# A change to a kernel

A Trainium2 kernel in raw Bass. Each change is traced through the code before it is run; then its result is given, and at the end why.

## The inputs

From the reference program:

~~~python
kernel_name = 'mk_adj_resnorm_d4_adj_64_3a7f29'
~~~

The reference program's inputs, by name, type and shape:

~~~text
x: float32 [3327, 64]
adj: float32 [3327, 3327]
L0_gnn_W: float32 [2, 128, 64]
L1_gnn_t: float32 [1]
L2_gnn_weight: float32 [64, 64]
L2_gnn_bias: float32 [64]
L3_gnn_W: float32 [64, 64]
L3_gnn_Theta: float32 [64, 64]
L3_gnn_Wq: float32 [64, 64]
L3_gnn_bq: float32 [64]
L3_gnn_Wv: float32 [64, 64]
L3_gnn_bv: float32 [64]
~~~

## The kernel

This version passes the check below. Parts that the changes do not touch are left out, as marked.

~~~python
from contextlib import ExitStack
import concourse.bass as bass
import numpy as np
from concourse import mybir
F32 = mybir.dt.float32
# ... lines 6 to 11 stand in the diff
RMAX = bass.bass_isa.ReduceOp.max
RADD = bass.bass_isa.ReduceOp.add
N = 3327
D = 64
P = 128
NB = (N + P - 1) // P
NP = NB * P
HALF = NP // 2
HB = NB // 2
RING = 4
EARLY_RING = 8
BANK = 512
HALF_CHUNKS = [(o, min(BANK, HALF - o)) for o in range(0, HALF, BANK)]
QUART = HALF // 2
QUART_CHUNKS = [(o, min(BANK, QUART - o)) for o in range(0, QUART, BANK)]
PIECE = HALF // 4
# ... lines 28 to 37 left out
PASSES = [("hop0", NB), ("hop1", NB), ("ode", NB), ("decay0", NB), ("decay1", NB)]
for _it in range(2):
    PASSES += [(f"{s}{_it}", NB) for s in ("edge", "att", "cos", "down", "up")]
BASE = {}
_n = 0
for _name, _count in PASSES:
    BASE[_name] = _n
    _n += _count
# ... lines 46 to 52 stand in the diff
    for name, _ in PASSES:
        if BASE[name] >= EARLY:
            return places
        places[name] = order, tuple(loads)
        for m in range(EARLY_RING if name in RESIDENT else 0, NB):
            loads[order[m % EARLY_RING]] += 1
        order = [order[m % EARLY_RING] for m in range(NB - EARLY_RING, NB)]
# ... lines 60 to 67 stand in the diff
    return ((0, 2), (1, 2), (2, 5), (0, 3))[c] if k % 2 == 0 else ((1, 3), (2, 3), (0, 3), (1, 3))[c]
def thresholds(it):
    base = THETA0 + (1.0 - np.exp(-LAM * it)) * (THETA_MAX - THETA0)
    return float(base), float(min(base, 0.8)), float(min(base, 0.7))
def build_program(nc, adj, adj_t, x_nodes, early_weights, late_weights, rows, bq, consts, decay_consts, x_kept, out):
    ctx = ExitStack()
    with ctx:
        def sb(name, cols, dt):
            return ctx.enter_context(nc.sbuf_tensor(name, [P, cols], dt))
        def sem(name):
            return ctx.enter_context(nc.semaphore(name))
# ... lines 79 to 85 stand in the diff
        col_rows = pairs[:, HALF:HALF + 2 * BANK]
        xw = sb("xw", NB * D, F32)
        cur = sb("cur", NB * D, F32)
        hats = sb("hats", NP + HALF, F32)
        hat_left, hat_right = hats[:, 0:NP], hats[:, NP:NP + HALF]
        early_b, late_b, decay_b = (hats[:, i * HALF:(i + 1) * HALF].bitcast(BF16) for i in range(3))
# ... lines 92 to 97 left out
        scr_a = work(NB * D)
# ... lines 99 to 104 left out
        early_slots = slots + [arena[:, NB * NP // 4 - i * NP:NB * NP // 4 - (i - 1) * NP]
                               for i in range(1, EARLY_RING - RING + 1)]
        support3 = query.bitcast(BF16)[:, 0:NB * 3 * D]
        nbr = [pairs[:, HALF + i * QUART:HALF + (i + 1) * QUART].bitcast(BF16) for i in range(4)]
        decay = [pairs[:, HALF + (4 + i) * QUART:HALF + (5 + i) * QUART] for i in range(2)]
        tri = decay_b[:, 0:P]
# ... lines 111 to 117 stand in the diff
             for i, n in enumerate(names)}
        rowt = sb("rowt", 2 * D + 1, F32)
        decay_bias, value_bias, query_bias = rowt[:, 0:D], rowt[:, D:2 * D], rowt[:, 2 * D:2 * D + 1]
        cst = sb("cst", 2 * P + 2 * NB, F32)
        ident, twice = cst[:, 0:P], cst[:, P:2 * P]
        real, not_real = cst[:, 2 * P:2 * P + NB], cst[:, 2 * P + NB:2 * P + 2 * NB]
        ident_b = sb("ident_b", P, BF16)
# ... lines 125 to 127 left out
        stat = sb("stat", 2 * D, F32)
# ... lines 129 to 137 left out
        cut = sb("cut", 2, F32)
        eps_t = sb("eps_t", 1, F32)
        ps = ctx.enter_context(nc.psum_tensor("ps", [P, 8 * BANK], F32))
        def bank(b, cols=BANK, at=0):
            return ps[:, b * BANK + at:b * BANK + at + cols]
        def by_half(t):
            return t.rearrange("p (h b d) -> p h b d", h=2, d=D)
        def node_psum(first):
            return ps[:, first * BANK:first * BANK + NB * D].rearrange("p (b h d) -> p h b d", h=2, d=D)
        def per_node(t):
            return t.unsqueeze(2).to_broadcast([P, NB, D])
        def per_node4(t):
            return t.rearrange("p (h b) -> p h b", h=2).unsqueeze(3).to_broadcast([P, 2, HB, D])
        def per_feature4(t):
            return t.unsqueeze(1).unsqueeze(1).to_broadcast([P, 2, HB, D])
        def pieces3(t, c):
# ... lines 154 to 162 stand in the diff
        const_loaded = sem("const_loaded")
        x_loaded = sem("x_loaded")
        late_loaded = sem("late_loaded")
        consts_made = sem("consts_made")
        consts_cast = sem("consts_cast")
        evac_act = sem("evac_act")
        evac_dve = sem("evac_dve")
        folded = sem("folded")
# ... lines 171 to 174 left out
        dve_chain = sem("dve_chain")
# ... lines 176 to 204 left out
        piece_read = sem("piece_read")
        negmax_ready = sem("negmax_ready")
        exp_done = sem("exp_done")
        rz_ready = sem("rz_ready")
        row_cut = sem("row_cut")
        pruned = sem("pruned")
        product_free = sem("product_free")
# ... lines 212 to 220 left out
        norm_rt = sem("norm_rt")
        deg_sq = sem("deg_sq")
        deg_rt = sem("deg_rt")
# ... lines 224 to 231 stand in the diff
        block = ctx.enter_context(nc.Block())
        def ring_of(name):
            return EARLY_RING if BASE[name] < EARLY else RING
        def each_block(eng, body, ring=RING):
            head = NB % ring
            for k in range(head):
                body(k, 0)
            with eng.Fori(0, NB // ring) as i:
                for k in range(head, head + ring):
                    body(k, i)
        def place_of(name, k):
            if BASE[name] < EARLY:
# ... lines 244 to 251 stand in the diff
            return slot
        def slot_of(name, k):
            return place_of(name, k)[0]
        def products_of(name):
            return att_prod if name.startswith("att") else prod
        @block.sync
        def _(sp):
            sp.dma_start(xw[:, :], x_nodes).then_inc(x_loaded, 16)
            def early_constants():
                sp.dma_start(cst[:, :], consts).then_inc(const_loaded, 16)
                sp.dma_start(early_wt, early_weights).then_inc(const_loaded, 16)
            def late_constants():
                sp.dma_start(wt[:, :], late_weights).then_inc(late_loaded, 16)
                sp.dma_start(rowt[:, 0:2 * D], rows).then_inc(late_loaded, 16)
                sp.dma_start(rowt[:, 2 * D:2 * D + 1], bq).then_inc(late_loaded, 16)
                sp.dma_start(query[:, 0:2 * P], decay_consts).then_inc(late_loaded, 16)
            def stream(name, source, quarter=None):
                ring = ring_of(name)
                down_rows = quarter is not None or name in DESCENDING
                def load(k, i):
                    n = BASE[name] + k
# ... lines 273 to 279 stand in the diff
                    else:
                        src = source[bass.ds(row, P), :].rearrange("p (h n) -> p h n", h=2)
                        src = src[:, :, quarter * QUART:(quarter + 1) * QUART]
                        dst = slot[:, 0:2 * QUART].rearrange("p (h n) -> p h n", h=2)
                    sp.dma_start(dst, src).then_inc(loaded, 16)
                if name == "hop0":
                    for k in range(NB % ring):
                        load(k, 0)
                    early_constants()
                    with sp.Fori(0, NB // ring) as i:
                        for k in range(NB % ring, NB % ring + ring):
                            load(k, i)
                    late_constants()
                    return
                if name not in RESIDENT:
                    each_block(sp, load, ring)
                    return
                head = NB % ring
                for k in range(head):
                    load(ring + k, 0)
# ... lines 300 to 324 stand in the diff
        @block.gpsimd
        def _(pool):
            pool.memset(zeros_b[:, :], 0.0).then_inc(consts_made, 1)
# ... lines 328 to 331 left out
            def feed(name, source):
                ring = ring_of(name)
                def copy(k, i):
                    pool.wait_ge(block_done, i * ring + (BASE[name] + k + EARLY_RING - 1))
                    at = i * (-ring * D) + (NB - 1 - k) * D if name in DESCENDING else i * (ring * D) + k * D
                    pool.tensor_copy(stat[:, k % 2 * D:(k % 2 + 1) * D], source[:, bass.ds(at, D)])\
                        .then_inc(stat_ready, 1)
                each_block(pool, copy, ring)
            def feed_decay(q):
                def copy(k, i):
                    pool.wait_ge(decay_used, i * EARLY_RING + (q * NB + k + 3))
                    at = i * (-EARLY_RING * 3 * D) + (NB - 1 - k) * 3 * D
                    pool.tensor_copy(stat3[k % 2], support3[:, bass.ds(at, 3 * D)]).then_inc(stat_ready, 1)
# ... lines 345 to 358 left out
            pool.tensor_tensor(blocks3(scr_b), blocks3(cur[:, :]), decay_bias.unsqueeze(1).to_broadcast([P, NB, D]),
                               ALU.add).then_inc(biased, 1)
            pool.wait_ge(support_ready, 1)
# ... lines 362 to 398 stand in the diff
                        for h in range(2):
                            last = mm(ps[h * D:(h + 1) * D, o:o + w], s, slot[:, h * HALF + o:h * HALF + o + w],
                                      start=k == 0)
                    last.then_inc(block_done, 1)
# ... lines 403 to 415 stand in the diff
                return to_nodes(agg_f, right, first, also)
            def to_nodes(left, right, first, also=None):
                for b in range(HB):
                    o = ps[:, first * BANK + b * P:first * BANK + (b + 1) * P]
                    last = mm(o, left[:, b * P:(b + 1) * P], right, stop=also is None)
                    if also is not None:
                        last = mm(o, xt[:, b * P:(b + 1) * P], also, start=False)
                return last
            def to_features(source, first):
                for b in range(HB):
                    for h in range(2):
                        last = mm(ps[h * D:(h + 1) * D, first * BANK + b * P:first * BANK + (b + 1) * P],
                                  source[:, (h * HB + b) * D:(h * HB + b + 1) * D], ident)
                return last
            def on_both_partition_halves(left, right, h, first):
                for o, w in HALF_CHUNKS:
                    last = mm(bank(first, w, o), left[h * D:(h + 1) * D, :], right[h * D:(h + 1) * D, o:o + w])
# ... lines 433 to 504 left out
            fold(3, ident, first=0).then_inc(folded, 1)
            def product(name, left, right):
# ... lines 507 to 510 left out
                def piece(k, c):
# ... lines 512 to 514 left out
                    pe.wait_ge(piece_read, (g * NB + k) * 4 + c + 1 - ago + 5)
                    for h, side in enumerate((LO, HI)):
                        last = mm(bank(2 * buf + h, PIECE), left[side, k * P:(k + 1) * P],
                                  right[side, c * PIECE:(c + 1) * PIECE])
                    last.then_inc(piece_ready, 1)
                def columns(k):
                    if sums:
# ... lines 522 to 528 stand in the diff
                        w = min(w, N - o)
                        m = s.shape[1]
                        last = mm(ps[32 * r:32 * r + m, (6 + c // 4) * BANK:(6 + c // 4) * BANK + w], s,
                                  moving[:, o:o + w], start=False)
                    last.then_inc(product_free if sums else block_done, 1)
# ... lines 534 to 559 left out
                for t in range(8):
                    last = pe.transpose(ps[:, 6 * BANK + t * P:6 * BANK + (t + 1) * P], col_rows[:, t * P:(t + 1) * P],
                                        ident)
                last.then_inc(colsum_t, 1)
            for it in range(2):
# ... lines 565 to 567 left out
                to_nodes(xt, W["value_w"], 0).then_inc(value_psum, 1)
                pe.wait_ge(value_ready, it + 1)
                def between(k, it=it):
                    if k == 1:
                        on_both_partition_halves(W["query_w"], xt, 0, 4).then_inc(query_half, 1)
                    elif k == 5:
                        pe.wait_ge(query_f32, 2 * it + 1)
                        on_both_partition_halves(W["query_w"], xt, 1, 4).then_inc(query_half, 1)
                    elif k == 9:
                        pe.wait_ge(query_f32, 2 * it + 2)
                        to_nodes(xt, W["hyper_w"], 4).then_inc(proj_psum, 1)
                    elif k == 13:
                        pe.wait_ge(proj_read, it + 1)
                        pe.wait_ge(hat_ready, it + 1)
                        to_features(scr_b, 4).then_inc(hat_psum, 1)
                    elif k == 16:
                        pe.wait_ge(hat_copied, 3 * it + 1)
                        on_both_partition_halves(twice, hat_right, 0, 4).then_inc(hat_psum, 1)
# ... lines 586 to 594 stand in the diff
                    pe.wait_ge(diagonal_ready, 2 * it + h + 1)
                    for o, w in HALF_CHUNKS:
                        last = mm(ps[h * D:(h + 1) * D, o:o + w], ones_b[:, 0:D],
# ... lines 598 to 639 stand in the diff
                act.wait_ge(block_done, EARLY_RING + n_done)
                act.activation(agg_f[:, 0:2 * BANK], ps[:, 0:2 * BANK], ACT.Copy).then_inc(evac_act, 1)
            def features(r, first=0):
                act.wait_ge(xt_psum, r + 1)
                act.activation(xt[:, 0:2 * BANK], bank(first, 2 * BANK), ACT.Copy).then_inc(xt_act, 1)
            def root(dst, src, ready, n, done, bias=0.0):
                act.wait_ge(ready, n)
                act.activation(dst, src, ACT.Sqrt, bias=bias).then_inc(done, 1)
            lns = [0]
            def layernorm_root():
                for h in range(2):
                    act.wait_ge(centred, 2 * lns[0] + h + 1)
                    act.activation(scr_b[:, h * HB * D:(h + 1) * HB * D],
                                   scr_a[:, h * HB * D:(h + 1) * HB * D], ACT.Square).then_inc(squared, 1)
# ... lines 654 to 658 left out
            act.wait_ge(folded, 1)
# ... lines 660 to 668 left out
            for q in range(2):
                def relu(k, i, q=q):
                    act.wait_ge(decay_used, i * EARLY_RING + (q * NB + k + 3))
                    for c, (o, w) in enumerate(QUART_CHUNKS):
                        act.wait_ge(tri_done, i * (4 * EARLY_RING) + (4 * (q * NB + k) + 2 * c + 1))
                        dst = decay[k % 2].bitcast(I16)[:, o:o + w]
                        act.activation(dst, bank(c, w), ACT.Relu).then_inc(relu_act, 1)
                each_block(act, relu, EARLY_RING)
            act.wait_ge(decay_used, 4 + 2 * NB)
            act.activation(agg_f[:, 0:QUART], bank(4, QUART), ACT.Copy).then_inc(evac_act, 1)
            layernorm_root()
            for it in range(2):
                features(3 + it)
                act.wait_ge(shift_ready, it + 1)
                for h in range(2):
                    act.wait_ge(query_half, 2 * it + h + 1)
                    act.activation(query[:, h * HALF:(h + 1) * HALF], bank(4, HALF), ACT.Identity,
                                   bias=tiny["query_shift"][:, :], scale=D ** -0.5).then_inc(query_f32, 1)
                root(small["structural"][:, :], small["imp"][:, :], struct_sq, it + 1, struct_done)
                root(small["norm"][:, :], small["rnorm"][:, :], norm_sq, it + 1, norm_rt)
                for n, dst in enumerate((hat_right, hat_left[:, 0:HALF], hat_left[:, HALF:NP])):
                    act.wait_ge(hat_psum, 3 * it + n + 1)
# ... lines 691 to 721 stand in the diff
        def _(dve):
            links = [0]
            def link(ins):
                links[0] += 1
                ins.then_inc(dve_chain, 1)
                dve.wait_ge(dve_chain, links[0])
            def evac(n_done, cols=HALF - 2 * BANK):
                dve.wait_ge(block_done, EARLY_RING + n_done)
                dve.tensor_copy(agg_f[:, 2 * BANK:HALF], ps[:, 2 * BANK:HALF]).then_inc(evac_dve, 1)
            def features(r, first=0):
                dve.wait_ge(xt_psum, r + 1)
                dve.tensor_copy(xt[:, 2 * BANK:HALF], bank(first, HALF - 2 * BANK, 2 * BANK)).then_inc(xt_dve, 1)
            lns = [0]
            def layernorm():
# ... lines 736 to 742 left out
                for h in range(2):
                    b = slice(h * HB, (h + 1) * HB)
                    dve.wait_ge(squared, 2 * lns[0] + h + 1)
                    last = dve.tensor_reduce(mean[:, b], q[:, b], axis=X, op=ALU.add)
# ... lines 747 to 790 left out
            for q in range(2):
                def relu(k, i, q=q):
                    for c, (o, w) in enumerate(QUART_CHUNKS):
                        dve.wait_ge(tri_done, i * (4 * EARLY_RING) + (4 * (q * NB + k) + 2 * c + 2))
                        dst = decay[k % 2].bitcast(I16)[:, QUART + o:QUART + o + w]
# ... lines 796 to 799 left out
                with dve.Fori(0, NB // EARLY_RING) as i:
                    for k in range(EARLY_RING):
                        dve.wait_ge(decay_used, i * EARLY_RING + (q * NB + k + 3))
# ... lines 803 to 808 left out
            dve.tensor_copy(agg_f[:, QUART:HALF], bank(6, QUART)).then_inc(evac_dve, 1)
            dve.wait_ge(folded, 4)
# ... lines 811 to 813 left out
            dve.tensor_scalar(cur[:, (NB - 1) * D:NB * D], cur[:, (NB - 1) * D:NB * D], real[:, NB - 1:NB], None,
                              ALU.mult).then_inc(x_ready, 1)
            def product_piece(name, k, c):
                g, bufs = PRODUCTS.index(name), products_of(name)
                if c == 0:
                    landed(dve, name, k, 0)
# ... lines 820 to 826 stand in the diff
                dve.tensor_tensor_reduce(out=pieces3(bufs[k % len(bufs)], c),
                                         in0=pieces_psum(piece_place(name, k, c)[0]),
                                         in1=pieces3(slot_of(name, k), c), scale=1.0, scalar=-3.0e38, op0=ALU.mult,
                                         op1=ALU.max, accum_out=max4[:, 4 * (k % 2) + c:4 * (k % 2) + c + 1])\
                    .then_inc(piece_read, 1)
            def product_max(name, k):
                g = PRODUCTS.index(name)
                dve.wait_ge(piece_read, (g * NB + k) * 4 + 4 + 5)
                b = k % len(products_of(name))
                dve.tensor_reduce(negmax[:, b:b + 1], max4[:, 4 * (k % 2):4 * (k % 2) + 4], axis=X, op=ALU.max,
                                  negate=True).then_inc(negmax_ready, 1)
                if name.startswith("att"):
                    dve.memset(gates[:, k % 2:k % 2 + 1], 0.0).then_inc(block_done, 1)
# ... lines 840 to 862 left out
            def column_sums(g, dst):
                dve.wait_ge(colsum_t, g + 1)
                for h, rows_, cols, at in ((0, (0, 4), 3, 0), (1, (0, 2), 3, 12), (1, (2, 4), 4, 18)):
                    v = bank(6 + h).rearrange("p (s r z) -> p r s z", r=4, z=32)[:, rows_[0]:rows_[1], 0:cols, 0]
                    o = dst[:, at:at + (rows_[1] - rows_[0]) * cols].rearrange("p (r s) -> p r s", s=cols)
                    last = dve.tensor_copy(o, v)
                return last
# ... lines 870 to 876 left out
            for it in range(2):
# ... lines 878 to 925 left out
                dve.tensor_tensor(hat_right[:, part], ps[:, part], hat_right[:, part], ALU.mult).then_inc(right_ready, 1)
                part = slice(2 * BANK, HALF)
                link(dve.tensor_tensor(hat_right[:, part], ps[:, part], hat_right[:, part], ALU.mult))
                dve.tensor_copy(hat_right[HI, HALF - 1:HALF], hat_right[HI, HALF - 2:HALF - 1]).then_inc(right_ready, 1)
                if it == 0:
                    dve.wait_ge(kept_read, 1)
                def cut_of(k):
                    dve.wait_ge(exp_done, (2 * it + 1) * NB + k + 1)
                    one = slice(k % 2, k % 2 + 1)
                    dve.scalar_tensor_tensor(out=cut[:, one], in0=rowsum[:, one], scalar=th_edge,
                                             in1=S["blocked"][:, k:k + 1], op0=ALU.mult, op1=ALU.add)\
                        .then_inc(row_cut, 1)
                def prune(k):
                    slot = slot_of(f"cos{it}", k)
                    dve.wait_ge(row_cut, it * NB + k + 1)
                    dve.scalar_tensor_tensor(out=slot[:, 0:N], in0=prod[k % 2][:, 0:N],
# ... lines 942 to 948 stand in the diff
                node_softmax(2 * it + 1, th_node, S["imp"])
                link(dve.scalar_tensor_tensor(out=S["imp"], in0=S["conn"], scalar=0.0, in1=S["imp"],
                                              op0=ALU.is_gt, op1=ALU.mult))
                link(dve.tensor_tensor(S["imp"], S["imp"], S["comp"], ALU.mult))
                dve.tensor_scalar(S["node_z"], S["conn"], 1e-6, None, ALU.max).then_inc(deg_sq, 1)
                column_rows(2 * it + 1)
                dve.wait_ge(deg_rt, it + 1)
                link(dve.reciprocal(S["dv"], S["dv"]))
# ... lines 957 to 990 stand in the diff
                                                   op0=ALU.max, op1=ALU.mult)
                if it == 0:
                    new.then_inc(x_ready, 1)
# ... lines 994 to 998 left out
def kernel(x, adj, L0_gnn_W, L1_gnn_t, L2_gnn_weight, L2_gnn_bias, L3_gnn_W, L3_gnn_Theta, L3_gnn_Wq, L3_gnn_bq,
# ... lines 1000 to 1006 left out
    x, adj = f(x), f(adj)
# ... lines 1008 to 1043 left out
~~~

## The check

Each version is built for the chip and then run in the instruction-level simulator with its race detector on. The run must end, and the outputs must be finite and agree with the reference within bounds. A version can fail by a data race, a semaphore race, a deadlock, NaN or inf, wrong values, a read of memory that it has not written, or a refusal by the build. The simulator fills memory that was never written with NaN and refuses most reads of bytes that still belong to an earlier tile.

## Change 1, to the kernel above

~~~diff
--- before.py
+++ after.py
@@ -6,6 +6,7 @@
 BF16 = mybir.dt.bfloat16
 I16 = mybir.dt.int16
 I8 = mybir.dt.int8
+F8 = mybir.dt.float8e4
 ALU = mybir.AluOpType
 ACT = mybir.ActivationFunctionType
 X = mybir.AxisListType.X
@@ -46,7 +47,7 @@
 EARLY = BASE["edge0"]
 RESIDENT = {"hop1", "ode"}
 DESCENDING = {"hop1"}
-AGGS = ["hop0", "hop1", "ode", "decay", "edge0", "down0", "up0", "edge1", "down1", "up1"]
+AGGS = ["hop0", "hop1", "ode", "decay"]
 PRODUCTS = ["att0", "cos0", "att1", "cos1"]
 def early_places():
     places, loads, order = {}, [0] * EARLY_RING, list(range(EARLY_RING))
@@ -60,8 +61,36 @@
         if PASSES[[n for n, _ in PASSES].index(name) + 1][0] in RESIDENT:
             order.reverse()
 EARLY_PLACES = early_places()
-def steps_of(name):
-    return 3 * RING if name.startswith("att") else RING
+LATE_SLOTS = 6
+KEPT_BLOCKS = RING
+ROW_ORDER = {"edge": list(range(NB)), "att": list(range(NB)), "cos": list(range(NB)),
+             "down": list(range(NB - KEPT_BLOCKS, NB)) + list(range(NB - KEPT_BLOCKS)),
+             "up": [h * HB + b for b in range(HB) for h in range(2)]}
+HOMES = {"edge": (0, 1, 2, 3), "att": (0, 1, 2, 3), "cos": (0, 1, 2, 3), "down": range(LATE_SLOTS),
+         "up": range(LATE_SLOTS)}
+PRUNES = NB + NB - KEPT_BLOCKS
+def late_places():
+    order, loads = EARLY_PLACES["decay1"]
+    last = {s: BASE["decay1"] + max(k for k in range(NB) if order[k % EARLY_RING] == s) for s in range(RING)}
+    last.update({s: EARLY - 1 for s in range(RING, LATE_SLOTS)})
+    count, places, resident = {s: 0 for s in range(LATE_SLOTS)}, {}, {}
+    for name, _ in PASSES:
+        if BASE[name] < EARLY:
+            continue
+        kind = name[:-1]
+        for k, row in enumerate(ROW_ORDER[kind]):
+            if kind == "down" and row in resident:
+                slot, free = resident[row], None
+            else:
+                slot = min(HOMES[kind], key=lambda s: last[s])
+                free = last[slot] + 1
+                count[slot] += 1
+            last[slot] = BASE[name] + k
+            places[name, k] = slot, count[slot], free
+            if kind == "cos" and row >= NB - KEPT_BLOCKS:
+                resident[row] = slot
+    return places
+LATE_PLACES = late_places()
 def piece_place(name, k, c):
     if name.startswith("att"):
         return (4 * k + c) % 3, 3
@@ -79,7 +108,8 @@
         slots = [sb(f"slot{i}", NP, F32) for i in range(RING)]
         arena = sb("arena", NB * NP // 4, F32)
         signs = arena[:, :].bitcast(I8)
-        signs3 = signs.rearrange("p (b n) -> p b n", b=NB)
+        sign_marks = arena[:, :].bitcast(F8)
+        sign_pairs = arena[:, :].bitcast(BF16)
         pairs = sb("pairs", 2 * NP, F32)
         prod = [pairs[:, i * NP:(i + 1) * NP] for i in range(2)]
         agg_f = pairs[:, 0:HALF]
@@ -111,7 +141,8 @@
         rest_tri = decay_b[:, P:2 * P]
         start_bits = decay_b[:, 2 * P:3 * P]
         stat3 = [decay_b[:, (3 + 2 * i) * P:(3 + 2 * i) * P + 3 * D] for i in range(2)]
-        sign_cols = [early_b, late_b]
+        late_slots = slots + [hat_left, pairs[:, HALF + 2 * BANK:HALF + 2 * BANK + NP]]
+        turned = [hat_right.bitcast(I16), agg_f.bitcast(I16)]
         wt = sb("wt", len(LATE_WEIGHTS) * P, F32)
         early_wt = hats[:, 0:len(EARLY_WEIGHTS) * P]
         W = {n: t[:, i * P:(i + 1) * P] for names, t in ((EARLY_WEIGHTS, early_wt), (LATE_WEIGHTS, wt))
@@ -154,9 +185,15 @@
             return t[:, 0:NP].rearrange("p (h n) -> p h n", h=2)[:, :, c * PIECE:(c + 1) * PIECE]
         def pieces_psum(buf):
             return ps[:, 2 * buf * BANK:2 * (buf + 1) * BANK].rearrange("p (h n) -> p h n", h=2)[:, :, 0:PIECE]
+        def halves(t):
+            return t.rearrange("p (h n) -> p h n", h=2)
+        def interleaved(t):
+            return t.rearrange("p (n h) -> p h n", h=2)
+        def chunk_of(c):
+            return slice(4 * c, min(4 * c + 4, HB))
         def blocks3(t):
             return t.rearrange("p (b d) -> p b d", d=D)
-        slot_loaded = [sem(f"slot_loaded{i}") for i in range(RING)]
+        slot_loaded = [sem(f"slot_loaded{i}") for i in range(LATE_SLOTS)]
         early_loaded = [sem(f"early_loaded{i}") for i in range(EARLY_RING)]
         block_done = sem("block_done")
         stat_ready = sem("stat_ready")
@@ -224,8 +261,11 @@
         down_ready = sem("down_ready")
         up_ready = sem("up_ready")
         value_ready = sem("value_ready")
-        col_ready = sem("col_ready")
-        signs_t = sem("signs_t")
+        down_evac = sem("down_evac")
+        agg_psum = sem("agg_psum")
+        edeg_read = sem("edeg_read")
+        turned_psum = sem("turned_psum")
+        turned_sbuf = sem("turned_sbuf")
         up_pruned = sem("up_pruned")
         out_ready = sem("out_ready")
         stored = sem("stored")
@@ -244,8 +284,8 @@
                 order, loads = EARLY_PLACES[name]
                 s = order[k % EARLY_RING]
                 return early_slots[s], early_loaded[s], loads[s] + k // EARLY_RING + (name not in RESIDENT)
-            n = BASE[name] + k - EARLY
-            return slots[n % RING], slot_loaded[n % RING], n // RING + 1
+            slot, loads, _ = LATE_PLACES[name, k]
+            return late_slots[slot], slot_loaded[slot], loads
         def landed(eng, name, k, i):
             slot, loaded, loads = place_of(name, k)
             eng.wait_ge(loaded, (loads + i) * 16)
@@ -273,7 +313,7 @@
                     row = i * (-ring * P) + (NB - 1 - k) * P if down_rows else i * (ring * P) + k * P
                     row = row if isinstance(row, int) else sp.snap(row)
                     used = n + 1 + EARLY_RING - ring
-                    sp.wait_ge(block_done, EARLY_RING + EARLY if name == "edge0" and k < 2 else i * ring + used)
+                    sp.wait_ge(block_done, i * ring + used)
                     slot, loaded, _ = place_of(name, k)
                     if quarter is None:
                         src, dst = source[bass.ds(row, P), :], slot[:, :]
@@ -300,25 +340,39 @@
                 with sp.Fori(0, NB // ring - 1) as i:
                     for k in range(head, head + ring):
                         load(ring + k, i)
+            def late_stream(name, source):
+                kind, it = name[:-1], int(name[-1])
+                for k, row in enumerate(ROW_ORDER[kind]):
+                    home, _, free = LATE_PLACES[name, k]
+                    if free is None:
+                        continue
+                    sp.wait_ge(block_done, EARLY_RING + free)
+                    if kind == "down" and home == 4 and k < 6:
+                        sp.wait_ge(piece_read, (2 * it + 2) * NB * 4 + 5)
+                    if kind == "down" and home == 5 and k < 6:
+                        sp.wait_ge(pruned, it * PRUNES + NB)
+                        sp.wait_ge(product_free, (2 * it + 2) * NB + 2)
+                    slot, loaded, _ = place_of(name, k)
+                    sp.dma_start(slot[:, :], source[row * P:(row + 1) * P, :]).then_inc(loaded, 16)
             stream("hop0", adj_t)
             stream("hop1", adj_t)
             stream("ode", adj_t)
             stream("decay0", adj_t, 0)
             stream("decay1", adj_t, 1)
             for it in range(2):
-                stream(f"edge{it}", adj)
+                late_stream(f"edge{it}", adj)
                 if it == 0:
                     sp.wait_ge(x_ready, 4)
                     sp.dma_start(x_kept, cur[:, :]).then_inc(kept, 16)
                     sp.wait_ge(kept, 16)
                     sp.sem_inc(kept_read, 1)
-                stream(f"att{it}", adj)
-                stream(f"cos{it}", adj)
-                stream(f"down{it}", adj)
+                late_stream(f"att{it}", adj)
+                late_stream(f"cos{it}", adj)
+                late_stream(f"down{it}", adj)
                 if it == 1:
                     sp.wait_ge(down_ready, 2)
                     sp.dma_start(xw[:, :], x_kept).then_inc(kept, 16)
-                stream(f"up{it}", adj_t)
+                late_stream(f"up{it}", adj_t)
             sp.wait_ge(out_ready, 1)
             sp.dma_start(out, blocks3(cur[:, :])[:, :, :]).then_inc(stored, 16)
             sp.wait_ge(stored, 16)
@@ -362,37 +416,21 @@
             feed_decay(0)
             feed_decay(1)
             for it in range(2):
-                pool.wait_ge(value_ready, it + 1)
-                feed(f"edge{it}", scr_a)
                 node_softmax(2 * it)
-                for k in range(NB):
-                    pool.wait_ge(row_cut, it * NB + k + 1)
-                    pool.tensor_scalar(signs[:, k * NP:k * NP + N], prod[k % 2][:, 0:N], cut[:, k % 2:k % 2 + 1], None,
-                                       ALU.is_lt).then_inc(product_free, 1)
                 node_softmax(2 * it + 1)
-                pool.wait_ge(down_ready, it + 1)
-                feed(f"down{it}", cur)
-                pool.wait_ge(up_ready, it + 1)
-                feed(f"up{it}", cur)
         @block.tensor
         def _(pe):
             pe.sem_inc(block_done, EARLY_RING)
             pe.sem_inc(piece_read, 5)
             pe.sem_inc(product_free, 2)
             pe.sem_inc(decay_used, 4)
-            pe.sem_inc(signs_t, 8)
-            pe.sem_inc(up_pruned, 2)
             stats_before = {n: sum(2 * NB if a == "decay" else NB for a in AGGS[:AGGS.index(n)]) for n in AGGS}
             def mm(o, l, r, start=True, stop=True):
                 return pe.matmul(o, l, r, start=start, stop=stop, skip_group_check=True)
-            def aggregate(name, pruned_base=None, between=None):
+            def aggregate(name, between=None):
                 ring = ring_of(name)
                 def step(k, i):
-                    if pruned_base is None:
-                        slot = landed(pe, name, k, i)
-                    else:
-                        slot = slot_of(name, k)
-                        pe.wait_ge(pruned, i * ring + (pruned_base + k + 1))
+                    slot = landed(pe, name, k, i)
                     pe.wait_ge(stat_ready, i * ring + (stats_before[name] + k + 1))
                     s = stat[:, k % 2 * D:(k % 2 + 1) * D]
                     for o, w in HALF_CHUNKS:
@@ -403,13 +441,20 @@
                 if between is None:
                     each_block(pe, step, ring)
                     return
-                first = 22 if ring == RING else 10
+                first = 10
                 for k in range(first):
                     step(k, 0)
                     between(k)
                 with pe.Fori(0, (NB - first) // ring) as i:
                     for k in range(first, first + ring):
                         step(k, i)
+            def gather(name, k, source, slot):
+                row = ROW_ORDER[name[:-1]][k]
+                for o, w in HALF_CHUNKS:
+                    for h in range(2):
+                        last = mm(ps[h * D:(h + 1) * D, o:o + w], source[:, row * D:(row + 1) * D],
+                                  slot[:, h * HALF + o:h * HALF + o + w], start=k == 0)
+                last.then_inc(block_done, 1)
             def fold(e, right, first=4, also=None):
                 pe.wait_ge(evac_act, e + 1)
                 pe.wait_ge(evac_dve, e + 1)
@@ -522,7 +567,7 @@
                         pe.wait_ge(rz_ready, it * NB + k + 1)
                         moving, s = att_prod[k % 3], row_rz[:, k % 3:k % 3 + 1]
                     else:
-                        pe.wait_ge(pruned, it * 2 * NB + k + 1)
+                        pe.wait_ge(pruned, it * PRUNES + k + 1)
                         moving, s = slot_of(name, k), ones32[:, :]
                     for c, (o, w) in enumerate(ROW_CHUNKS):
                         r = c % 4
@@ -586,9 +631,11 @@
                     elif k == 19:
                         pe.wait_ge(hat_copied, 3 * it + 2)
                         on_both_partition_halves(twice, hat_right, 1, 4).then_inc(hat_psum, 1)
-                aggregate(f"edge{it}", between=between)
-                pe.wait_ge(evac_act, 5 + 3 * it)
-                pe.wait_ge(evac_dve, 5 + 3 * it)
+                for k in range(NB):
+                    gather(f"edge{it}", k, scr_a, landed(pe, f"edge{it}", k, 0))
+                    between(k)
+                pe.wait_ge(evac_act, 5 + 2 * it)
+                pe.wait_ge(evac_dve, 5 + 2 * it)
                 pe.wait_ge(hat_copied, 3 * it + 3)
                 product(f"att{it}", query, edge_right)
                 for h in range(2):
@@ -598,42 +645,43 @@
                                   diagonals[:, h * HALF + o:h * HALF + o + w])
                 last.then_inc(mask_psum, 1)
                 product(f"cos{it}", hat_left, hat_right)
-                aggregate(f"down{it}", pruned_base=(2 * it + 1) * NB)
-                fold(5 + 3 * it, ident).then_inc(folded, 1)
-                name = f"up{it}"
-                pe.wait_ge(up_ready, it + 1)
-                def turn(k, i, c, it=it):
-                    o, w = HALF_CHUNKS[c]
+                def turn(pair, it=it):
+                    for g, rows_ in enumerate((range(16), range(16, NB))):
+                        if pair:
+                            pe.wait_ge(turned_sbuf, it * NB + 2 * (pair - 1) + g + 1)
+                        for q in rows_:
+                            last = pe.transpose(ps[:, 4 * BANK + q * D:4 * BANK + (q + 1) * D].bitcast(BF16),
+                                                sign_pairs[:, q * HALF + pair * P:q * HALF + (pair + 1) * P],
+                                                ident_b[:, :])
+                        last.then_inc(turned_psum, 1)
+                pe.wait_ge(down_ready, it + 1)
+                for k in range(NB):
+                    if k == NB - 1:
+                        pe.wait_ge(edeg_read, it + 1)
+                        turn(0)
+                    pe.wait_ge(pruned, it * PRUNES + NB + max(0, k - KEPT_BLOCKS + 1))
+                    gather(f"down{it}", k, cur, slot_of(f"down{it}", k))
+                for c in range(4):
+                    pe.wait_ge(down_evac, 4 * it + c + 1)
                     if c == 0:
-                        pe.wait_ge(col_ready, i * RING + (it * NB + k + 1))
-                    pe.wait_ge(up_pruned, i * (4 * RING) + (4 * (it * NB + k) + c + 1))
-                    for h in range(2):
-                        for t in range(0, w, P):
-                            last = mm(bank(4 + 2 * (c % 2) + h, P, t),
-                                      sign_cols[k % 2][:, h * HALF + o + t:h * HALF + o + t + P], ident_b[:, :])
-                    last.then_inc(signs_t, 1)
-                def gather(k, i, c, it=it, name=name):
-                    o, w = HALF_CHUNKS[c]
-                    slot = slot_of(name, k)
-                    pe.wait_ge(up_pruned, i * (4 * RING) + (4 * (it * NB + k) + c + 3))
-                    if c == 0:
-                        pe.wait_ge(stat_ready, i * RING + (stats_before[name] + k + 1))
-                    for h in range(2):
-                        last = mm(ps[h * D:(h + 1) * D, o:o + w], stat[:, k % 2 * D:(k % 2 + 1) * D],
-                                  slot[:, h * HALF + o:h * HALF + o + w], start=k == 0)
-                    if c == 3:
-                        last.then_inc(block_done, 1)
-                def up_step(k, i):
-                    for c in range(4):
-                        turn(k, i, c)
-                        if c >= 2:
-                            gather(k, i, c - 2)
-                        elif k > 0:
-                            gather(k - 1, i, c + 2)
-                each_block(pe, up_step)
-                gather(NB - 1, 0, 2)
-                gather(NB - 1, 0, 3)
-                fold(6 + 3 * it, W["theta"]).then_inc(folded, 1)
+                        pe.wait_ge(turned_sbuf, it * NB + 2)
+                    for b in range(HB)[chunk_of(c)]:
+                        last = mm(ps[:, 4 * BANK + b * P:4 * BANK + (b + 1) * P], agg_f[:, b * P:(b + 1) * P], ident)
+                    last.then_inc(agg_psum, 1)
+                def up_gather(k, it=it):
+                    pe.wait_ge(up_pruned, it * NB + k + 1)
+                    if k % 8 == 0:
+                        pe.wait_ge(up_ready, 4 * it + k // 8 + 1)
+                    gather(f"up{it}", k, cur, slot_of(f"up{it}", k))
+                for pair in range(HB):
+                    up_gather(2 * pair)
+                    if pair == 0:
+                        pe.wait_ge(up_ready, 4 * it + 4)
+                        turn(1)
+                    if pair + 2 < HB:
+                        turn(pair + 2)
+                    up_gather(2 * pair + 1)
+                fold(5 + 2 * it, W["theta"]).then_inc(folded, 1)
         @block.scalar
         def _(act):
             def evac(n_done, e):
@@ -691,31 +739,46 @@
                     act.activation(dst, bank(4, HALF), ACT.Copy).then_inc(hat_copied, 1)
                 act.wait_ge(block_done, EARLY_RING + BASE[f"att{it}"])
                 act.activation(edge_right[:, 0:2 * BANK], ps[:, 0:2 * BANK], ACT.Copy).then_inc(evac_act, 1)
-                def exps(name, k, i):
-                    steps, bufs = steps_of(name), products_of(name)
-                    act.wait_ge(negmax_ready, i * steps + (PRODUCTS.index(name) * NB + k + 1))
+                def exps(name, k):
+                    bufs = products_of(name)
+                    act.wait_ge(negmax_ready, PRODUCTS.index(name) * NB + k + 1)
                     b = k % len(bufs)
                     act.activation(bufs[b][:, 0:N], bufs[b][:, 0:N], ACT.Exp, bias=negmax[:, b:b + 1],
                                    accum_out=rowsum[:, b:b + 1]).then_inc(exp_done, 1)
-                each_block(act, lambda k, i: exps(f"att{it}", k, i), steps_of(f"att{it}"))
+                for k in range(NB):
+                    exps(f"att{it}", k)
                 def node_exp(r):
                     act.wait_ge(soft_bias, r + 1)
                     act.activation(small["node_e"][:, :], small["node_z"][:, :], ACT.Exp, bias=tiny["ngmax"][:, :],
                                    accum_out=tiny["psum_"][:, :]).then_inc(part_sum, 1)
                 node_exp(2 * it)
+                def exp_and_sign(k):
+                    exps(f"cos{it}", k)
+                    act.wait_ge(row_cut, it * NB + k + 1)
+                    act.activation(interleaved(sign_marks[:, k * NP:(k + 1) * NP]), halves(prod[k % 2][:, 0:NP]),
+                                   ACT.Sign, bias=cut[:, k % 2:k % 2 + 1], scale=-1.0, saturate=False)                        .then_inc(product_free, 1)
                 act.wait_ge(right_ready, 2 * it + 2)
-                each_block(act, lambda k, i: exps(f"cos{it}", k, i))
+                for k in range(NB):
+                    exp_and_sign(k)
                 node_exp(2 * it + 1)
                 root(small["dv"][:, :], small["node_z"][:, :], deg_sq, it + 1, deg_rt)
-                evac(BASE[f"up{it}"], 5 + 3 * it)
-                act.wait_ge(down_ready, it + 1)
-                def columns(k, i):
-                    act.wait_ge(signs_t, i * (4 * RING) + (4 * (it * NB + k) + 4))
-                    at = i * (RING * P) + k * P
-                    dst = sign_cols[k % 2].rearrange("p (b n) -> p b n", b=NB)
-                    act.activation(dst, signs3[:, :, bass.ds(at, P)], ACT.Copy).then_inc(col_ready, 1)
-                each_block(act, columns)
-                evac(BASE[f"up{it}"] + NB, 6 + 3 * it)
+                def copy_turned(pair):
+                    for g, cols in enumerate((slice(0, 16 * P), slice(16 * P, NP))):
+                        act.wait_ge(turned_psum, it * NB + 2 * pair + g + 1)
+                        if pair == 1:
+                            act.wait_ge(agg_psum, 4 * it + 4)
+                        elif pair:
+                            act.wait_ge(up_pruned, it * NB + 2 * (pair - 1))
+                        act.activation(turned[pair % 2][:, cols],
+                                       ps[:, 4 * BANK:4 * BANK + HALF].bitcast(I16)[:, cols], ACT.Copy)\
+                            .then_inc(turned_sbuf, 1)
+                copy_turned(0)
+                act.wait_ge(block_done, EARLY_RING + BASE[f"up{it}"])
+                for c, (o, w) in enumerate(HALF_CHUNKS):
+                    act.activation(agg_f[:, o:o + w], ps[:, o:o + w], ACT.Copy).then_inc(down_evac, 1)
+                for pair in range(1, HB):
+                    copy_turned(pair)
+                evac(BASE[f"up{it}"] + NB, 5 + 2 * it)
                 if it == 1:
                     layernorm_root()
         @block.vector
@@ -820,7 +883,7 @@
                     if name.startswith("cos"):
                         dve.wait_ge(product_free, g * NB + k + 1)
                         if k >= 2:
-                            dve.wait_ge(pruned, (g - 1) * NB + k - 1)
+                            dve.wait_ge(pruned, g // 2 * PRUNES + k - 1)
                     elif k >= 3:
                         dve.wait_ge(product_free, g * NB + k - 2 + 2)
                 dve.wait_ge(piece_ready, (g * NB + k) * 4 + c + 1)
@@ -942,7 +1005,6 @@
                                              scalar=cut[:, k % 2:k % 2 + 1], in1=slot[:, 0:N], op0=ALU.is_ge,
                                              op1=ALU.mult, accum_out=S["conn"][:, k:k + 1]).then_inc(pruned, 1)
                 cosine_pass(f"cos{it}", cut_of, prune)
-                link(dve.memset(signs3[:, :, N:NP], 0))
                 link(dve.tensor_tensor(S["imp"], S["conn"], S["norm"], ALU.mult))
                 link(dve.tensor_tensor(S["imp"], S["imp"], real, ALU.mult))
                 link(dve.tensor_tensor(S["node_z"], S["imp"], not_real, ALU.add))
@@ -957,34 +1019,36 @@
                 link(dve.tensor_tensor(S["imp"], S["imp"], S["dv"], ALU.mult))
                 dve.tensor_tensor(blocks3(cur[:, :]), blocks3(xw[:, :]), per_node(S["imp"]), ALU.mult)\
                     .then_inc(down_ready, 1)
-                def down(k, i):
-                    slot = landed(dve, f"down{it}", k, i)
-                    at = i * (RING * NP) + k * NP
-                    dve.scalar_tensor_tensor(out=slot[:, 0:N], in0=signs[:, bass.ds(at, N)], scalar=0.0,
-                                             in1=slot[:, 0:N], op0=ALU.is_le, op1=ALU.mult).then_inc(pruned, 1)
-                down(0, 0)
-                down(1, 0)
-                link(column_sums(2 * it + 1, S["edeg"]))
-                link(dve.tensor_scalar(S["edeg"], S["edeg"], 1e-6, None, ALU.max))
-                link(dve.reciprocal(S["edeg"], S["edeg"]))
-                with dve.Fori(0, NB // RING) as i:
-                    for k in range(2, 2 + RING):
-                        down(k, i)
-                evac(BASE[f"up{it}"])
-                dve.wait_ge(folded, 5 + 2 * it)
-                dve.tensor_tensor(by_half(cur[:, :]), node_psum(4), per_node4(S["edeg"]), ALU.mult).then_inc(up_ready, 1)
-                def up(k, i):
-                    slot = landed(dve, f"up{it}", k, i)
-                    v = slot[:, :].rearrange("p (h n) -> p h n", h=2)
-                    for c, (o, w) in enumerate(HALF_CHUNKS):
-                        dve.wait_ge(signs_t, i * (4 * RING) + (4 * (it * NB + k) + c + 9))
-                        b = 4 + 2 * (c % 2)
-                        s = ps[:, b * BANK:(b + 2) * BANK].rearrange("p (h n) -> p h n", h=2)[:, :, 0:w]
-                        dve.scalar_tensor_tensor(out=v[:, :, o:o + w], in0=s, scalar=0.0, in1=v[:, :, o:o + w],
-                                                 op0=ALU.is_le, op1=ALU.mult).then_inc(up_pruned, 1)
-                each_block(dve, up)
+                def down(k):
+                    slot = halves(landed(dve, f"down{it}", k, 0)[:, :])
+                    row = ROW_ORDER["down"][k]
+                    dve.scalar_tensor_tensor(out=slot, in0=interleaved(signs[:, row * NP:(row + 1) * NP]), scalar=0.0,
+                                             in1=slot, op0=ALU.is_le, op1=ALU.mult).then_inc(pruned, 1)
+                for k in range(KEPT_BLOCKS, NB):
+                    down(k)
+                    if k == KEPT_BLOCKS + 1:
+                        column_sums(2 * it + 1, S["edeg"]).then_inc(edeg_read, 1)
+                        dve.wait_ge(edeg_read, it + 1)
+                        link(dve.tensor_scalar(S["edeg"], S["edeg"], 1e-6, None, ALU.max))
+                        link(dve.reciprocal(S["edeg"], S["edeg"]))
+                def up(k):
+                    slot = landed(dve, f"up{it}", k, 0)[:, :]
+                    dve.wait_ge(turned_sbuf, it * NB + k // 2 * 2 + 2)
+                    dve.scalar_tensor_tensor(out=slot, in0=interleaved(turned[k // 2 % 2].bitcast(I8))[:, k % 2],
+                                             scalar=0.0, in1=slot, op0=ALU.is_le, op1=ALU.mult).then_inc(up_pruned, 1)
+                def normalise(c):
+                    dve.wait_ge(agg_psum, 4 * it + c + 1)
+                    dve.tensor_tensor(by_half(cur[:, :])[:, :, chunk_of(c)], node_psum(4)[:, :, chunk_of(c)],
+                                      per_node4(S["edeg"])[:, :, chunk_of(c)], ALU.mult).then_inc(up_ready, 1)
+                up(0)
+                normalise(0)
+                up(1)
+                for c in range(1, 4):
+                    normalise(c)
+                for k in range(2, NB):
+                    up(k)
                 evac(BASE[f"up{it}"] + NB)
-                dve.wait_ge(folded, 6 + 2 * it)
+                dve.wait_ge(folded, 5 + it)
                 for h in range(2):
                     new = dve.scalar_tensor_tensor(out=by_half(cur[:, :] if it == 0 else scr_a)[:, h],
                                                    in0=node_psum(4)[:, h], scalar=0.0, in1=per_node4(S["dv"])[:, h],
~~~

### Trace

1. Hunks in order.
- `F8` is a new dtype. `AGGS` shrinks to four names.
- `late_places` gives each late block a slot out of six, a load count and a `free` count.
- `sign_marks` and `sign_pairs` view `arena`. `late_slots` adds `hat_left` and `pairs[:, 2688:6016]`. `turned` is `hat_right` and `agg_f`.
- `slot_loaded` grows to six. Five semaphores replace `col_ready` and `signs_t`.
- `late_stream` replaces the late `stream` calls.
- Pool loses the late feeds and the sign writes. PE loses two preloads.
- PE gets `gather`, `turn`, and the down and up schedules. ACT gets `exp_and_sign`, `copy_turned` and the down evacuation.
- DVE gets new `down`, `up`, `normalise` and new counts for `pruned` and `folded`.

2. Slots by hand: NB=26, NP=3328, HALF=1664, HB=13, EARLY=130. For edge0, `last` of slots 0..3 holds the last decay1 block in each slot, and `free` is one more. Each load waits `EARLY_RING + free` on `block_done`, so exactly that block has been consumed. Cos uses four homes in rotation, so rows 22..25 end in four different slots and become down k=0..3 with `free` None. Down k=4 and 5 take slots 4 and 5, because every other slot has `last` at least BASE["down"]. Down k=6 takes row 22's slot after gather 0. In iteration 1, slots 4 and 5 again have the lowest `last`, so `k < 6` still catches both.

3. Are the new slots' old contents dead when the DMA lands? Slot 4 is `hat_left`, the cos stationary operand. The wait is `(2 * it + 2) * NB * 4 + 5`: for it=0, 208+5, which is att plus cos pieces plus the preload of 5. Every cos piece matmul has then finished. Slot 5 lies across both `prod` buffers. It waits for `pruned` at 26 (all cos prunes) and `product_free` at 54 = 2 + 26 att + 26 signs. Slot 5 starts at 2688, after `col_rows` (1664..2688) and `agg_f` (0..1664), and ends below 6656. No overlap with those two remains.

4. Sign writes. ACT runs `exps`, waits `row_cut`, then writes Sign(cut − prod) as one byte at position 2n+h of row k. Its read after its own exp is covered, since `cut_of` waited `exp_done` before `row_cut`. It reads `halves(prod[k % 2][:, 0:NP])`, one column beyond N; were those bytes written? The four `pieces3` writes cover 8×416 = 3328 columns, so yes. Could exp k+1 behind sign k lock up? Sign k needs only exp k and the DVE's cut k; DVE's piece for k+2 waits `product_free` through sign k. No cycle is printed; the body of `cosine_pass` is left out. Values: +1.0 has a positive int8 byte, −1.0 a negative one, zero a zero byte, so `is_le 0` keeps prod ≥ cut, matching the old `is_lt`.

5. Does anything read the last signs too early? The piece waits reach only sign 23. DVE `down` reads rows 0..21. PE `turn` reads rows up to 25, but first waits `down_ready`, made by the DVE after `deg_rt`, which ACT signals after all signs. The PSUM page of the Trainium skill calls the ScalarE queue strict FIFO with updates firing at completion, which gives the order.

6. Down on PE. k=0..3 wait `pruned` at 48·it+26; k=4 waits 27; k=25 waits 48. DVE increments 22 times there, so PRUNES=48 is right, as are `g // 2 * PRUNES + k - 1` and the column wait. Column sums sit in banks 6 and 7; `turn(0)` waits `edeg_read`, set after the DVE read them. Banks 4 and 5 last held cos pieces, whose reads precede `down_ready`.

7. `turn` layout: 26 blocks of 64 fp32 columns, q=0..15 in banks 4 and 5, the rest in 6 and 7; no block crosses a bank. Input and output are both bf16, and the TensorE may write a transpose in its input dtype. The unit-step, 128-wide run is the form the PSUM page lists as landing at its own addresses. Byte pairs such as 0x38B8 are finite normal bf16. A zero mark could make a subnormal, but it needs prod to equal cut exactly. ACT copies int16 to int16 through fp32, exact below 2^24.

8. Mask orientation. Pair element n of row q holds columns n and HALF+n. After the transpose, partition p of pair b holds columns b·128+p and 1664+b·128+p. `up(k)` with k=2b+h picks byte h and the adj_t block h·13+b, which is what `ROW_ORDER["up"]` loads. `gather` uses the same row of `cur`.

9. Hand-over. ACT copies pair 0 to `hat_right`, then banks 0..3 into `agg_f`. PE waits `down_evac` and `turned_sbuf` 2, then writes bank 4+c. `normalise(c)` reads that bank only. `chunk_of(3)` is block 12 alone. `up_gather` at k=0, 8, 16, 24 needs `up_ready` 1..4, and b=0, 4, 8, 12 begin chunks 0..3. Gather 0 overwrites banks 0..3 only after all four evacuations.

10. Up loop for a cycle. `turn(1)` waits `up_ready` 4, which needs up(0), up(1) and the normalises; those need only pair 0. `turn(2)` waits copy 1, which waits `agg_psum` 4. Copy 2 waits `up_pruned` 2, so `turned[0]` has been read by up(0) and up(1). Middle, p=5: `turn(7)` waits copy 6, which waits `up_pruned` 10; PE has already passed gather 10. Last: p=10 issues `turn(12)`, whose copy waits `up_pruned` 22, that is, pair 10; up(24) then waits `turned_sbuf` 26. Six slots let load k start after gather k−6. It moves. Each half-turn waits its own group's previous copy, so ACT and PE stay on different banks.

11. Folds. `evac_act` counts: four early, edge0 5, up0 6, edge1 7, up1 8. The waits `5 + 2 * it` and fold 5+2·it (6 and 8) agree; `evac_dve` loses its down evacuation likewise. `folded` reaches 5 and 6, and the DVE waits 5+it. The up evacuation overwrites `agg_f`, which is `turned[1]`, only after all 26 gathers, hence after every `up`.

12. Removed waits. Pool's late feeds go together with every late `stat_ready` wait; edge reads `scr_a` after `value_ready`. The preloads of `up_pruned` and `signs_t` go with their offsets. Net five more semaphores is small; SBUF gains no allocation.

13. Legality. An fp8 write to SBUF by ACT, stride 2, has no alignment limit at one byte. `saturate=False` is a builder argument on which the Trainium skill does not say anything. Other tenants of `arena` in left-out lines cannot be checked.

14. Weighing: no fault was followed to an end. The riskiest new access is the slot 5 load over both `prod` buffers, closed by `sp.wait_ge(product_free, (2 * it + 2) * NB + 2)` with the `pruned` wait. Remaining risk is in the builder argument and hidden lines. The forecast is a pass.

Verdict before the run: it passes the check (chance of passing: 80 in 100).

### Result

The version failed with a data race.

~~~text
RaceCondition: Single-core race (core 0)
READ(conn) without proper synchronization with prior op WRITE(conn) which is DVE instruction #812, but this READ is only synchronized with DVE instructions through #811.
Prior Instruction I-9777 : DVE TensorScalarPtr wait:S[row_cut]>=26 out=[dt.float32@slot1_set:[[3328, 128], [1, 3327]], dt.float32@conn_set+25:[[26, 128], [1, 1]]] in=[dt.float32@pairs_set+3328:[[6656, 128], [1, 3327]], dt.float32@cut_set+1:[[2, 128], [1, 1]], dt.float32@slot1_set:[[3328, 128], [1, 3327]]] op0=AluOpType.is_ge reverse0=False op1=AluOpType.mult reverse1=False apply_transpose=False is_tensor_scalar_addr=False is_scalar_tensor_tensor=True is_tensor_tensor_scan=False negate_second_output=False  update:S[pruned]++1
Current Instruction I-9778 : DVE TensorTensor out=[dt.float32@imp_set:[[26, 128], [1, 26]]] in=[dt.float32@conn_set:[[26, 128], [1, 26]], dt.float32@norm_set:[[26, 128], [1, 26]]] op=AluOpType.mult  update:S[dve_chain]++1
~~~

## Trying a fix

The message pairs prior I-9777, DVE instruction #812, with current I-9778. I-9777 is `prune(25)`: it waits `row_cut` 26, writes `conn` column 25 through `accum_out` and increments `pruned`. I-9778 reads all 26 columns of `conn` to form `imp`, but is synchronized only through #811. Queue order on one engine does not make that result visible. Before the change, `link(dve.memset(signs3[:, :, N:NP], 0))` stood between them; its wait on `dve_chain` covered the memset and, by in-order completion, the prunes before it. The change deleted that line and its wait. A repair has to make the DVE wait for the last prune. Each iteration adds 26 + 22 = 48 to `pruned`, so the count is `it * PRUNES + NB`. Restoring the memset is needless, since ACT now writes all NP sign bytes. The new `edeg` chain, printed elsewhere, has its waits.

~~~diff
--- before.py
+++ after.py
@@ -1006,4 +1006,5 @@
                                              op1=ALU.mult, accum_out=S["conn"][:, k:k + 1]).then_inc(pruned, 1)
                 cosine_pass(f"cos{it}", cut_of, prune)
+                dve.wait_ge(pruned, it * PRUNES + NB)
                 link(dve.tensor_tensor(S["imp"], S["conn"], S["norm"], ALU.mult))
                 link(dve.tensor_tensor(S["imp"], S["imp"], real, ALU.mult))
~~~

The wait asks for 26 in iteration 0 and 74 in iteration 1, exactly what the DVE has issued by then, so it cannot lock up. The first increment beyond it comes from `down(4)`, which follows on the same engine, so the count is not raced. No memory or semaphore is added. The risk is a second fault in the turned masks, the slot 5 load or left-out lines, which this early stop hid. A pass is likelier than not. Chance of passing: 77 in 100.

The patched version passed the check.

The run confirms that the wait of the DVE on its last prune cures the race, and that no second fault stood behind it in this check; the patched version was not run on a chip. The wait holds back the DVE, whose next instruction needs the column, so nothing of the change is given up. The sign write by ACT, the turned masks and the six slots stay.

## Why change 1 failed

What protected these lines before was a side effect: the wait in `link` on the memset also covered the prune issued before it. The rule comes from the message and from the Trainium skill's VectorE page: the DRAIN does not make a same-engine read-after-write safe, and stale reads were measured on trn2 in similar pairs. A chip could therefore read a stale `conn` column; this pair was not run there.

The trace in hindsight. Step 12 went wrong. It set out to list removed waits but named only Pool's feeds with their `stat_ready` waits and the preloads; the deleted memset is missing there and in step 1. Step 4 came nearest, by finding that the pieces written to `prod` cover all NP columns that ACT's sign write reads, which makes the memset's padding unneeded. The trace never names the memset, and it never considers the wait inside `link`.

The printed code pointed at the gap, although the body of `cosine_pass`, which could have ended in a wait, is left out. The piece wait `g // 2 * PRUNES + k - 1` at k=25 asks for 24 prunes of that pass, so that wait alone leaves the last two uncovered. The message counts the DVE's instructions through #811 as covered, so only `prune(25)`, #812, was still open. Step 6 checked those counts for PE and for the piece loop, but not for the DVE's own read after the loop. Step 14's statement that the remaining risk lay in the builder argument and hidden lines falls with step 12. The recounted slot, fold and `turned_sbuf` numbers hold, and the patched version passed with them unchanged.

To carry over. When an instruction is deleted together with its wait, check which earlier writes that wait also covered, those of the same engine included, such as an `accum_out` column that the next DVE instruction reads.
